# A change to a kernel

A Trainium2 kernel in raw Bass for eight cores. Each change is traced through the code before it is run; then its result is given, and at the end why.

## The inputs

From the reference program:

~~~python
kernel_name = 'mk_seq_preln_d1_jaxref_1024_a85ac7'
def setup_inputs(seed: int = 0):
    np.random.seed(seed)
    _w = jnp.asarray
    def _L0_attn_setup():
        import jax, jax.numpy as jnp
        import numpy as np
        N_HEAD = 16
        key = jax.random.key(seed)
        ks = jax.random.split(key, 5)
        B, T, C = (4, 1024, 1024)
        d = C // N_HEAD
        x = jax.random.normal(ks[0], (B, T, C), dtype=jnp.float32)
        w_attn = jax.random.normal(ks[1], (C, 3 * C), dtype=jnp.float32) * 0.02
        w_proj = jax.random.normal(ks[2], (C, C), dtype=jnp.float32) * 0.02
        embk = 0.02 * jax.random.normal(ks[3], (T, d), dtype=jnp.float32)
        embv = 0.02 * jax.random.normal(ks[4], (T, d), dtype=jnp.float32)
        return {'x': x, 'w_attn': w_attn, 'w_proj': w_proj, 'embk': embk, 'embv': embv}
    _L0_attn_in = _L0_attn_setup()
    def _L0_ffn_setup():
        import jax, jax.numpy as jnp
        import numpy as np
        B, S, D, H, E = (4, 2048, 1024, 2048, 8)
        key = jax.random.key(seed)
        ks = jax.random.split(key, 8)
        scale = 0.02
        return {'x': jax.random.normal(ks[0], (B, S, D), dtype=jnp.float32), 'Wr': jax.random.normal(ks[1], (D, E), dtype=jnp.float32) * scale, 'br': jnp.zeros((E,), dtype=jnp.float32), 'W1': jax.random.normal(ks[2], (E, D, H), dtype=jnp.float32) * scale, 'b1': jnp.zeros((E, H), dtype=jnp.float32), 'W2': jax.random.normal(ks[3], (E, H, D), dtype=jnp.float32) * scale, 'b2': jnp.zeros((E, D), dtype=jnp.float32)}
    _L0_ffn_in = _L0_ffn_setup()
    _d = {
        "L0_attn_x": _L0_attn_in["x"],
        "L0_attn_w_attn": _L0_attn_in["w_attn"],
        "L0_attn_w_proj": _L0_attn_in["w_proj"],
        "L0_attn_embk": _L0_attn_in["embk"],
        "L0_attn_embv": _L0_attn_in["embv"],
        "L0_ffn_Wr": _L0_ffn_in["Wr"],
        "L0_ffn_br": _L0_ffn_in["br"],
        "L0_ffn_W1": _L0_ffn_in["W1"],
        "L0_ffn_b1": _L0_ffn_in["b1"],
        "L0_ffn_W2": _L0_ffn_in["W2"],
        "L0_ffn_b2": _L0_ffn_in["b2"],
    }
    _x0 = _d["L0_attn_x"]
    _d["L0_attn_x"] = jax.random.normal(jax.random.fold_in(jax.random.key(seed), 1), (8, 2048, 1024), dtype=_x0.dtype)
    del _x0
    return _d
~~~

## The kernel

This version passes the check below. Parts that the changes do not touch are left out, as marked.

~~~python
import numpy as np
import ml_dtypes
import concourse.bass as bass
import concourse.mybir as mybir
from concourse.bass_utils import run_bass_kernel_spmd
from concourse.bass import AP
from contextlib import ExitStack
F32 = mybir.dt.float32
U32 = mybir.dt.uint32
I32 = mybir.dt.int32
BF16 = mybir.dt.bfloat16
AF = mybir.ActivationFunctionType
ALU = mybir.AluOpType
AXX = mybir.AxisListType.X
T = 2048
C = 1024
NT = 16
HD = 2048
NE = 8
NEGBIG = -1.0e30
NV = 256
NU = 128
ND = 1024
NK = 1152
WR = 1280
PAD = 384
NSLOT = 8
R_AHEAD = 10
Y_LAG = 8
NB = 15
NA = 8
XW = 1040
OUT = 1 << 20
NCONST = 13 * 16
NCROW = 8 + 7 + 64 + NB
WP = 4
class Ring:
    def __init__(self, size):
        self.at = {}
        self.uses = [0] * size
        self.n = 0
    def take(self, key):
        k = self.n % len(self.uses)
        self.n += 1
        self.at[key] = (k, self.uses[k])
        self.uses[k] += 1
def first_key(i):
    return max(0, (i - 8) * 128)
def chunks(n):
    return [(c, min(c + 512, n)) for c in range(0, n, 512)]
def projection_order():
    order = [("xtr", t, 0) for t in range(4)]
    for g in range(4):
        groups = [("q", g, p) for p in range(8)] + [("k", g, p) for p in range(8)] + [("v", g, s) for s in range(8)]
        for n, group in enumerate(groups):
            order.append(group)
            if g < 3 and n in (3, 8, 13, 18):
                order.append(("xtr", 4 * g + 4 + (n - 3) // 5, 0))
    return order
def distances(i):
    return min(i + 1, 8) * 128
def attention_order():
    order = [("r", v, c) for v in range(R_AHEAD) for c in range(len(chunks(distances(v // 16))))]
    order += [("rw", u, 0) for u in range(R_AHEAD // 2)] + [("rd", 0, 0), ("rd", 1, 0)]
    pending = None
    for n in range(NV + Y_LAG + 20):
        keys = range(len(chunks((n // 16 + 1) * 128)) if n < NV else 0)
        ahead = range(len(chunks(distances((n + R_AHEAD) // 16))) if n + R_AHEAD < NV else 0)
        groups = range((n - 2) // 128 + 1 if 0 <= n - 2 < NV else 0)
        for c in range(4):
            if c in keys:
                order.append(("qk", n, c))
            if c in ahead:
                order.append(("r", n + R_AHEAD, c))
            if c == 0 and 0 <= n - 1 < NV:
                order.append(("exp", n - 1, 0))
            if c in groups:
                order.append(("t", (n - 2, c), 0))
                if pending:
                    order.append(("av", pending, 0))
                pending = (n - 2, c)
        if n == NV + 2:
            order.append(("av", pending, 0))
        w = n - Y_LAG
        if 0 <= w < NV:
            order.append(("yrel", w, 0))
            if w % 8 == 7:
                order.append(("ys", w // 16, w % 16 // 8))
        if n % 2 == 1:
            if n + R_AHEAD < NV:
                order.append(("rw", (n + R_AHEAD) // 2, 0))
        else:
            m = n // 2
            if m + 2 < NU:
                order.append(("rd", m + 2, 0))
            if 0 <= m - 1 < NU:
                order.append(("pw", m - 1, 0))
            if 0 <= m - 2 < NU:
                order.append(("bt", m - 2, 0))
        i, e = divmod(n - Y_LAG - 15, 16)
        if 0 <= i < NT:
            if e == 0:
                order.append(("xl", i, 0))
            elif e == 2:
                order += [("yt", i, 0), ("proj", i, 0)]
            elif e == 4:
                order += [("nsc", i, 0), ("norm", i, 0), ("xst", i, 0)]
            elif e == 6:
                order.append(("xt", i, 0))
            elif e == 8:
                order.append(("lg", i, 0))
    return order
def build():
    nc = bass.Bass("TRN2", target_bir_lowering=False)
    x_in = nc.dram_tensor("x", [T, C], F32, kind="ExternalInput").ap()
    w_attn = nc.dram_tensor("w_attn", [C, 3 * C], F32, kind="ExternalInput").ap()
    w_proj = nc.dram_tensor("w_proj", [C, C], F32, kind="ExternalInput").ap()
    ekr_in = nc.dram_tensor("ekr", [64, ND], F32, kind="ExternalInput").ap()
    evr_in = nc.dram_tensor("evr", [ND, 64], F32, kind="ExternalInput").ap()
    wr_in = nc.dram_tensor("wr", [128, 64], F32, kind="ExternalInput").ap()
    br_in = nc.dram_tensor("br", [1, NE], F32, kind="ExternalInput").ap()
    w1_in = nc.dram_tensor("w1", [NE * 128, 8 * HD], F32, kind="ExternalInput").ap()
    b1_in = nc.dram_tensor("b1", [NE * 128, 16], F32, kind="ExternalInput").ap()
    w2_in = nc.dram_tensor("w2", [NE * 128, 16 * C], F32, kind="ExternalInput").ap()
    b2_in = nc.dram_tensor("b2", [NE, C], F32, kind="ExternalInput").ap()
    eye_bf = nc.dram_tensor("eye_bf", [128, 128], BF16, kind="ExternalInput").ap()
    crow_in = nc.dram_tensor("crow", [1, NCROW], F32, kind="ExternalInput").ap()
    pcol_in = nc.dram_tensor("pcol", [128, 2], F32, kind="ExternalInput").ap()
    tokid_in = nc.dram_tensor("tokid", [128, NT], I32, kind="ExternalInput").ap()
    upper_in = nc.dram_tensor("upper", [128, 128], BF16, kind="ExternalInput").ap()
    y_out = nc.dram_tensor("y", [T, C], F32, kind="ExternalOutput").ap()
    xs_w = nc.dram_tensor("xs", [NB * 256, XW // 2], I32, kind="Internal").ap()
    xs = xs_w.bitcast(BF16)
    btab = nc.dram_tensor("btab", [40, C], BF16, kind="Internal").ap()
    x_spill = nc.dram_tensor("x_spill", [T, C], F32, kind="Internal").ap()
    rs = nc.dram_tensor("rs", [NSLOT * 2 * 128, WR], BF16, kind="Internal").ap()
    bm = nc.dram_tensor("bm", [NSLOT * 2 * 128, WR], BF16, kind="Internal").ap()
# ... lines 138 to 162 left out
    with ExitStack() as gctx:
        E = gctx.enter_context
        def sem(name):
            return E(nc.semaphore(name))
        eye_sb = E(nc.sbuf_tensor("eye_sb", [128, 128], BF16))
        upper_sb = E(nc.sbuf_tensor("upper_sb", [128, 128], BF16))
        onesm_sb = E(nc.sbuf_tensor("onesm_sb", [128, 128], BF16))
        crow_sb = E(nc.sbuf_tensor("crow_sb", [128, NCROW], F32))
        pcol_sb = E(nc.sbuf_tensor("pcol_sb", [128, 2], F32))
        tokid_sb = E(nc.sbuf_tensor("tokid_sb", [128, NT], I32))
        br_sb = E(nc.sbuf_tensor("br_sb", [128, NE], F32))
        wr_sb = E(nc.sbuf_tensor("wr_sb", [128, 64], BF16))
        ekr_sb = E(nc.sbuf_tensor("ekr_sb", [128, ND], BF16))
        evf_sb = E(nc.sbuf_tensor("evf_sb", [128, 64], F32))
        st_sb = E(nc.sbuf_tensor("st_sb", [128, 64], F32))
        cst_sb = E(nc.sbuf_tensor("cst_sb", [128, 8], F32))
        mx_sb = E(nc.sbuf_tensor("mx_sb", [128, 2 * 16], F32))
        sum_sb = E(nc.sbuf_tensor("sum_sb", [128, 2 * 16], F32))
        ysc_sb = E(nc.sbuf_tensor("ysc_sb", [128, 2 * 16], F32))
        lg_sb = E(nc.sbuf_tensor("lg_sb", [128, 128], F32))
        xt_sb = E(nc.sbuf_tensor("xt_sb", [128, 2 * C], F32))
# ... lines 184 to 200 left out
        s_tab = sem("s_tab")
        s_exp = sem("s_exp")
        s_pw = [sem(f"s_pw{k}") for k in range(4)]
        s_bt = [sem(f"s_bt{k}") for k in range(3)]
        s_av = sem("s_av")
        s_yr = sem("s_yr")
        s_ysd = sem("s_ysd")
        s_ys = sem("s_ys")
        s_wp = sem("s_wp")
        s_xq = [sem(f"s_xq{k}") for k in range(2)]
        s_spill = [sem(f"s_spill{k}") for k in range(2)]
        s_xn2 = sem("s_xn2")
        s_btab = sem("s_btab")
        s_bst = sem("s_bst")
        s_bld = sem("s_bld")
        s_rt = sem("s_rt")
        s_rexp = sem("s_rexp")
        s_rank = sem("s_rank")
        s_scat = sem("s_scat")
        s_wf = [sem(f"s_wf{k}") for k in range(2)]
        s_w1 = [sem(f"s_w1{k}") for k in range(2)]
        s_w2 = [sem(f"s_w2{k}") for k in range(2)]
        s_b1 = [sem(f"s_b1{k}") for k in range(2)]
        s_xb = [sem(f"s_xb{k}") for k in range(3)]
        s_meta = [sem(f"s_meta{k}") for k in range(4)]
        s_xg = [sem(f"s_xg{k}") for k in range(3)]
        s_h = sem("s_h")
        s_relu = sem("s_relu")
        s_o = sem("s_o")
        s_ev = sem("s_ev")
        s_y = [sem(f"s_y{k}") for k in range(3)]
        with ExitStack() as actx:
            A = actx.enter_context
            q_sb = A(nc.sbuf_tensor("q_sb", [128, NT * XW], BF16))
            pt_sb = A(nc.sbuf_tensor("pt_sb", [128, 3 * 1024], BF16))
            neg_sb = A(nc.sbuf_tensor("neg_sb", [128, 128], BF16))
            evr_sb = A(nc.sbuf_tensor("evr_sb", [128, 8 * 64], BF16))
            gap_sb = A(nc.sbuf_tensor("gap_sb", [128, 128], BF16))
            k_sb = A(nc.sbuf_tensor("k_sb", [128, 8 * T], BF16))
            v_sb = A(nc.sbuf_tensor("v_sb", [128, 16 * C], BF16))
            with ExitStack() as p1:
                B = p1.enter_context
                xnT = B(nc.sbuf_tensor("xnT", [128, 2 * 8 * 512], BF16))
                wqkv_sb = B(nc.sbuf_tensor("wqkv_sb", [128, 8 * 3072], BF16))
                xn_sb = B(nc.sbuf_tensor("xn_sb", [128, 2 * C], BF16))
                zero_sb = B(nc.sbuf_tensor("zero_sb", [128, WR // 2], BF16))
                fill_sb = B(nc.sbuf_tensor("fill_sb", [128, XW], BF16))
                btab_sb = B(nc.sbuf_tensor("btab_sb", [40, C], BF16))
                bt32_sb = B(nc.sbuf_tensor("bt32_sb", [40, C], F32))
            rel_sb = A(nc.sbuf_tensor("rel_sb", [128, 6 * (PAD + NK)], BF16))
            prv_sb = A(nc.sbuf_tensor("prv_sb", [128, 4 * ND], BF16))
            p_sb = A(nc.sbuf_tensor("p_sb", [128, 2 * 2 * T], BF16))
            bt_sb = A(nc.sbuf_tensor("bt_sb", [128, 6 * ND], BF16))
            s_sb = A(nc.sbuf_tensor("s_sb", [128, 2 * T], F32))
            wproj_sb = A(nc.sbuf_tensor("wproj_sb", [128, 8 * C], BF16))
            y_sb = A(nc.sbuf_tensor("y_sb", [128, C], BF16))
            yT_sb = A(nc.sbuf_tensor("yT_sb", [128, C], BF16))
            ps_s = [A(nc.psum_tensor(f"ps_s{k}", [128, 512], F32)) for k in range(4)]
            ps_t = [A(nc.psum_tensor(f"ps_t{k}", [128, 1024], BF16)) for k in range(2)]
            ps_y = [A(nc.psum_tensor(f"ps_y{k}", [128, 512], F32)) for k in range(2)]
        with ExitStack() as fctx:
            A = fctx.enter_context
            hT_sb = A(nc.sbuf_tensor("hT_sb", [128, 2 * 4096], BF16))
            xg_sb = A(nc.sbuf_tensor("xg_sb", [128, 3 * 2 * C], F32))
            w_sb = A(nc.sbuf_tensor("w_sb", [128, 2 * 32768], BF16))
            ohx_sb = A(nc.sbuf_tensor("ohx_sb", [40, NB * 128], BF16))
            bias_sb = A(nc.sbuf_tensor("bias_sb", [40, C], BF16))
            b1_sb = A(nc.sbuf_tensor("b1_sb", [128, 2 * 16], F32))
            xb_sb = A(nc.sbuf_tensor("xb_sb", [128, 3 * 2 * C], BF16))
            meta_sb = A(nc.sbuf_tensor("meta_sb", [128, 4 * 4], I32))
            d_sb = A(nc.sbuf_tensor("d_sb", [128, 128], F32))
            pr_sb = A(nc.sbuf_tensor("pr_sb", [128, 128], F32))
            oh_sb = A(nc.sbuf_tensor("oh_sb", [128, 128], BF16))
            r16_sb = A(nc.sbuf_tensor("r16_sb", [128, 5 * 16], F32))
            r8_sb = A(nc.sbuf_tensor("r8_sb", [128, 4 * 8], F32))
            cmp_sb = A(nc.sbuf_tensor("cmp_sb", [128, 8 * 23], F32))
            eb_sb = A(nc.sbuf_tensor("eb_sb", [128, 3 * NB], F32))
            pos_sb = A(nc.sbuf_tensor("pos_sb", [128, NT], U32))
            widx_sb = A(nc.sbuf_tensor("widx_sb", [128, NB], U32))
        steps = [(n % 2) * NA + n // 2 for n in range(NB)]
        last_group = max(grp_no, key=grp_no.get)
        N_MS = 10
        N_NEG = NSLOT * 2 * 16
        q_f = q_sb[:].bitcast(F32).tensor
        q_i = q_sb[:].bitcast(I32).tensor
        def xt(i):
            return xt_sb[:, (i % 2) * C:(i % 2 + 1) * C]
        def xn(i):
            return xn_sb[:, (i % 2) * C:(i % 2 + 1) * C]
        ekr32 = v_sb[:, 0:2 * ND].bitcast(F32)
        evr32 = v_sb[:, 2 * ND:2 * ND + 1024].bitcast(F32)
        def xn2(i):
            return q_sb[:, i * XW:i * XW + C]
        def qT(v):
            i, h = divmod(v, 16)
            return q_sb[64 * (h % 2):64 * (h % 2) + 64, i * XW + h // 2 * 128:i * XW + (h // 2 + 1) * 128]
        def kT(v, a, b):
            h = v % 16
            return k_sb[64 * (h % 2):64 * (h % 2) + 64, h // 2 * T + a:h // 2 * T + b]
        def rel(v, a, b):
            o = v % 6 * (PAD + NK) + PAD
            return rel_sb[:, o + a:o + b]
        def prv(v, a, b):
            o = v % 4 * ND
            return prv_sb[:, o + a:o + b]
        def pw(v, a, b):
            o = v % 4 * T
            return p_sb[:, o + a:o + b]
        def bt(v):
            o = v % 6 * ND
            return bt_sb[:, o:o + ND]
        def sums(v):
            o = v // 16 % 2 * 16 + v % 16
            return sum_sb[:, o:o + 1]
        def neg_max(v, n):
            o = v % 4 * 8 + n
            return mx_sb[:, o:o + 1]
        def key_chunks(v):
            return chunks((v // 16 + 1) * 128)
        def count(u, ring, by=16):
            return by * (u // ring + 1)
        def w1(q, k0, k1):
            return w_sb[:, q * 32768 + k0 * HD:q * 32768 + k1 * HD]
        def w2(q, m0, m1):
            return w_sb[:, q * 32768 + 16384 + m0 * C:q * 32768 + 16384 + m1 * C]
        def xb(n):
            return xb_sb[:, (n % 3) * 2 * C:(n % 3 + 1) * 2 * C]
        def hT(n, m):
            return hT_sb[:, (n % 2) * 4096 + m * 256:(n % 2) * 4096 + (m + 1) * 256]
        def xg(n, half):
            o = (n % 3 * 2 + half) * C
            return xg_sb[:, o:o + C]
        def meta_gate(n, half):
            o = (n % 4 * 2 + half) * 2
            return meta_sb[:, o:o + 1].bitcast(F32)
        def meta_token(n, half):
            o = (n % 4 * 2 + half) * 2
            return meta_sb[:, o + 1:o + 2].bitcast(U32)
        def per_tile(t):
            return t.rearrange("p (i e) -> p i e", e=8)
        def spread_e(t16):
            return AP(t16.tensor, t16.offset, [t16.ap[0], [1, NT], [0, 8]])
        def spread_i(t8):
            return AP(t8.tensor, t8.offset, [t8.ap[0], [0, NT], [1, 8]])
        iota8 = crow_sb[:, 0:8]
        thr7 = crow_sb[:, 8:15]
        low88 = crow_sb[:, 15:79]
        bidx = crow_sb[:, 79:79 + NB]
        mx16, sum16, gate16, v16, pos16 = [r16_sb[:, k * 16:(k + 1) * 16] for k in range(5)]
        nb8, end8, s8, n8 = [r8_sb[:, k * 8:(k + 1) * 8] for k in range(4)]
        eb, same, wf = [eb_sb[:, k * NB:(k + 1) * NB] for k in range(3)]
        ps_rank = ps_y[1]
        ps_o = [ps_t[0][:].bitcast(F32), ps_t[1][:].bitcast(F32), ps_y[0][:], ps_y[1][:]]
        def bank_done(eng, key):
            k, use = bank_of[key]
            eng.wait_ge(s_free[k], use + 1)
        def bank_ready(eng, key):
            k, use = bank_of[key]
            eng.wait_ge(s_full[k], use + 1)
            return k
        def tbank_ready(eng, key):
            k, use = tbanks.at[key]
            eng.wait_ge(s_tfull[k], use + 1)
            return k
        def first_stage_over(eng):
            bank_ready(eng, ("v", 3, 7))
            eng.wait_ge(s_neg, 2 * N_NEG)
            eng.wait_ge(s_zero, N_NEG)
            eng.wait_ge(s_xsz, 16 * 2 * NB)
            eng.wait_ge(s_bst, 16)
        def sync_prog(sp):
# ... lines 372 to 382 left out
            sp.wait_ge(s_fill, 2)
            for b in range(2 * NB):
                sp.dma_start(out=xs_w[b * 128:(b + 1) * 128, :], in_=fill_sb[:].bitcast(I32)).then_inc(s_xsz, 16)
            for kind, u, b in stage2:
                i = u // 8 if kind in ("rw", "rd", "pw", "bt") else u
                if kind in ("rw", "rd", "pw", "bt"):
                    lo, n = first_key(i), (i + 1) * 128
                    nn, nd = n - lo, distances(i)
                    slot = (u % NSLOT) * 2 * 128 * WR
                    dram_skew = [[WR - 1, 128], [128 * WR, 2], [1, nn]]
                if kind == "rw":
                    for v in (2 * u, 2 * u + 1):
                        for c in range(len(chunks(nd))):
                            bank_done(sp, ("r", v, c))
                    if u >= NSLOT:
                        sp.wait_ge(s_rd[(u - NSLOT) % 3], count(u - NSLOT, 3))
                    sp.dma_start(out=AP(rs.tensor, slot + 128 + ND - nd, [[WR, 128], [128 * WR, 2], [1, nd]]),
                                 in_=AP(prv_sb[:].tensor, (u % 2) * 2 * ND, [[4 * ND, 128], [ND, 2], [1, nd]])
                                 ).then_inc(s_rw[u % 4], 16)
                elif kind == "rd":
                    sp.wait_ge(s_rw[u % 4], count(u, 4))
                    if u == 0:
                        sp.wait_ge(s_neg, 2 * N_NEG)
# ... lines 406 to 411 left out
                elif kind == "pw":
                    sp.wait_ge(s_exp, 2 * u + 2)
                    if u == 0:
                        sp.wait_ge(s_zero, N_NEG)
                    if u >= NSLOT:
                        sp.wait_ge(s_bt[(u - NSLOT) % 3], count(u - NSLOT, 3, 32))
                    sp.dma_start(out=AP(bm.tensor, slot + WR - 1 - nn, dram_skew),
                                 in_=AP(p_sb[:].tensor, (u % 2) * 2 * T + lo, [[4 * T, 128], [T, 2], [1, nn]])
                                 ).then_inc(s_pw[u % 4], 16)
                elif kind == "bt":
                    sp.wait_ge(s_pw[u % 4], count(u, 4))
                    if u >= 3:
                        sp.wait_ge(s_yr, 2 * u - 4)
                    for hh in range(2):
                        row = ((u % NSLOT) * 2 + hh) * 128
# ... lines 427 to 441 left out
            sp.wait_ge(s_scat, 16 * NT)
            for n, b in enumerate(steps):
                if n >= 4:
                    sp.wait_ge(s_y[(n - 4) % 3], 32 * ((n - 4) // 3 + 1))
# ... lines 446 to 455 left out
            for k in range(3):
                sp.wait_ge(s_y[k], 32 * ((NB - k + 2) // 3))
        def scalar_prog(act):
            act.wait_ge(s_ms, N_MS)
            def norm_scale(n):
                o = (n % 2) * 32
                act.wait_ge(s_st, 3 * (n + 1))
                act.activation(st_sb[:, o + 16:o + 17], st_sb[:, o + 14:o + 15], AF.Ln, bias=cst_sb[:, 0:1]).then_inc(s_rs, 1)
                act.wait_ge(s_rs, 2 * n + 1)
                act.activation(st_sb[:, o + 15:o + 16], st_sb[:, o + 16:o + 17], AF.Exp, bias=cst_sb[:, 2:3],
                               scale=cst_sb[:, 1:2]).then_inc(s_rs, 1)
# ... lines 467 to 487 left out
            for kind, u, b in stage2:
                if kind == "r":
                    if u == 0 and b == 0:
                        first_stage_over(act)
                    elif u >= 4 and u % 2 == 0 and b == 0:
                        act.wait_ge(s_rw[(u // 2 - 2) % 4], count(u // 2 - 2, 4))
                    a, e = chunks(distances(u // 16))[b]
                    k = bank_ready(act, ("r", u, b))
                    act.copy(prv(u, a, e), ps_s[k][:, 0:e - a]).then_inc(s_free[k], 1)
                elif kind == "exp":
                    i = u // 16
                    last = len(key_chunks(u)) - 1
                    if u >= 4:
                        act.wait_ge(s_pw[(u // 2 - 2) % 4], count(u // 2 - 2, 4))
                        tbank_ready(act, ("t", (u - 4, (u - 4) // 128)))
                    if u % 16 == 0 and i >= 2:
# ... lines 504 to 506 left out
                    act.activation(pw(u, 0, n), s_sb[:, u % 2 * T:u % 2 * T + n], AF.Exp, bias=neg_max(u, last),
                                   scale=-1.0, accum_out=sums(u)).then_inc(s_exp, 1)
                elif kind == "t" and grp_no[u] % 3 == 2:
                    copy_group(act, act.copy, u)
# ... lines 511 to 533 left out
        def copy_group(eng, copy, key):
            n = grp_no[key]
            v, g = key
            w = min(8, v // 16 + 1 - 8 * g) * 128
            k = tbank_ready(eng, ("t", key))
            if n >= 3:
                eng.wait_ge(s_av, n - 2)
            copy(pt_sb[:, (n % 3) * 1024:(n % 3) * 1024 + w], ps_t[k][:, 0:w]).then_inc(s_tfree[k], 1)
        def vector_prog(dve):
# ... lines 543 to 555 left out
            def norm_stats(n, src):
                o = (n % 2) * 32
                dve.bn_stats(st_sb[:, o:o + 6], src[:, 0:512]).then_inc(s_st, 1)
                dve.bn_stats(st_sb[:, o + 6:o + 12], src[:, 512:1024]).then_inc(s_st, 1)
                dve.wait_ge(s_st, 3 * n + 2)
                dve.bn_aggr(st_sb[:, o + 13:o + 15], st_sb[:, o:o + 12]).then_inc(s_st, 1)
            def norm_tile(t):
                o = (t % 2) * 32
                dve.wait_ge(s_x[t % 2], 16 * (t // 2 + 1))
                norm_stats(t, xt(t))
                dve.wait_ge(s_rs, 2 * t + 2)
                if t >= 2:
                    tbank_ready(dve, ("xtr", t - 2))
                dve.tensor_scalar(xn(t), xt(t), st_sb[:, o + 13:o + 14], st_sb[:, o + 15:o + 16],
                                  ALU.subtract, ALU.mult).then_inc(s_xn, 1)
            ev_last = AP(evf_sb[:].tensor, 0, [[64, 128], [0, 8], [1, 64]])
            norm_tile(0)
            for kind, g, p in stage1:
                if kind == "xtr" and g + 1 < NT:
                    norm_tile(g + 1)
                    if g == 3:
# ... lines 577 to 580 left out
                elif kind == "v":
                    k = bank_ready(dve, (kind, g, p))
                    o = (4 * g + p // 2) * C + (p % 2) * 512
                    if g == 0 and p == 0:
                        dve.wait_ge(s_tab, 2)
                    dve.tensor_tensor(v_sb[:, o:o + 512].rearrange("p (h d) -> p h d", d=64),
# ... lines 587 to 590 left out
            for kind, u, b in stage2:
                if kind == "qk":
# ... lines 593 to 595 left out
                    if b == 0:
                        dve.wait_ge(s_rd[u // 2 % 3], count(u // 2, 3))
                        if u >= 2:
                            dve.wait_ge(s_exp, u - 1)
                        else:
                            dve.wait_ge(s_tab, 3)
                    else:
                        bank_done(dve, ("qk", u, b - 1))
                    k = bank_ready(dve, ("qk", u, b))
                    if e <= lo:
                        zero = rel(u, -1, 0)
                        bias = AP(zero.tensor, zero.offset, [zero.ap[0], [0, e - a]])
                    else:
                        bias = rel(u, a - lo, e - lo)
                    dve.tensor_tensor_reduce(s_sb[:, u % 2 * T + a:u % 2 * T + e], ps_s[k][:, 0:e - a], bias, -1.0,
                                             3.0e38 if b == 0 else neg_max(u, b - 1), ALU.add, ALU.min,
                                             neg_max(u, b)).then_inc(s_free[k], 1)
                elif kind == "t" and grp_no[u] % 3 != 2:
                    copy_group(dve, dve.tensor_copy, u)
                elif kind == "ys":
                    i = u
                    tot = sum_sb[:, (i % 2) * 16 + 8 * b:(i % 2) * 16 + 8 * b + 8]
                    inv = ysc_sb[:, b * 16:b * 16 + 8]
                    dve.wait_ge(s_yr, 16 * i + 8 * b + 8)
                    if i >= 1:
                        tbank_ready(dve, ("yt", i - 1))
# ... lines 622 to 655 left out
            dve.wait_ge(s_rt, 5)
            dve.tensor_tensor(per_tile(oh_sb[:]), spread_i(iota8), spread_e(v16), ALU.is_equal).then_inc(s_rt, 1)
            dve.wait_ge(s_rexp, 1)
            dve.tensor_reduce(sum16, per_tile(pr_sb[:]), axis=AXX, op=ALU.add).then_inc(s_rt, 1)
# ... lines 660 to 688 left out
            dve.wait_ge(s_rt, 20)
            dve.tensor_reduce(pos16, per_tile(lg_sb[:]), axis=AXX, op=ALU.add).then_inc(s_rt, 1)
            dve.wait_ge(s_rt, 21)
            dve.tensor_copy(pos_sb[:], pos16).then_inc(s_rt, 1)
            ind = cmp_sb[:, 0:7 * NB].rearrange("p (b e) -> p b e", e=7)
            dve.tensor_tensor(ind, AP(end8.tensor, end8.offset, [end8.ap[0], [0, NB], [1, 7]]),
                              AP(bidx.tensor, bidx.offset, [bidx.ap[0], [1, NB], [0, 7]]), ALU.is_le).then_inc(s_rt, 1)
            dve.wait_ge(s_rt, 23)
            dve.tensor_reduce(eb, ind, axis=AXX, op=ALU.add).then_inc(s_rt, 1)
            dve.memset(same, 0.0).then_inc(s_rt, 1)
            dve.wait_ge(s_rt, 25)
            dve.tensor_tensor(same[:, 1:NA], eb[:, 1:NA], eb[:, 0:NA - 1], ALU.is_equal).then_inc(s_rt, 1)
            dve.tensor_tensor(same[:, NA + 1:NB], eb[:, NA + 1:NB], eb[:, NA:NB - 1], ALU.is_equal).then_inc(s_rt, 1)
            dve.wait_ge(s_rt, 27)
            dve.tensor_scalar(wf, same, float(OUT), pcol_sb[:, 0:1], ALU.mult, ALU.add).then_inc(s_rt, 1)
            dve.wait_ge(s_rt, 28)
            dve.scalar_tensor_tensor(widx_sb[:], eb, 128.0, wf, ALU.mult, ALU.add).then_inc(s_rt, 1)
            dve.tensor_scalar(ohx_sb[:].rearrange("p (b t) -> p b t", t=128),
                              AP(eb.tensor, eb.offset, [[3 * NB, 40], [1, NB], [0, 128]]),
                              pcol_sb[0:40, 1:2], None, ALU.is_equal).then_inc(s_rt, 1)
            for n in range(NB):
                dve.wait_ge(s_xg[n % 3], 32 * (n // 3 + 1))
                for half in range(2):
                    for dc in range(2):
                        dve.wait_ge(s_o, 4 * n + 2 * half + dc + 1)
# ... lines 714 to 716 left out
        def tensor_prog(pe):
            def bank_free(key):
                k, use = bank_of[key]
                if use > 0:
                    pe.wait_ge(s_free[k], use)
                return k
            def tbank_free(key):
                k, use = tbanks.at[key]
                if use > 0:
                    pe.wait_ge(s_tfree[k], use)
                return k
            def transposes(key, src, n):
                k = tbank_free(key)
                for cb in range(n):
                    ins = pe.transpose(ps_t[k][:, cb * 128:(cb + 1) * 128], src[:, cb * 128:(cb + 1) * 128], eye_sb[:])
                ins.then_inc(s_tfull[k], 1)
            pe.wait_ge(s_const, NCONST)
            for kind, g, p in stage1:
# ... lines 735 to 738 left out
                if p == 0:
                    pe.wait_ge(s_wq["qkv".index(kind)], 128)
                if kind == "q" and p == 0:
                    for t in range(4 * g, 4 * g + 4):
                        tk, use = tbanks.at[("xtr", t)]
                        pe.wait_ge(s_tfree[tk], use + 1)
                k = bank_free((kind, g, p))
                for kk in range(8):
                    xcol = (g % 2) * 4096 + kk * 512
                    if kind == "v":
                        ins = pe.matmul(ps_s[k][:], xnT[:, xcol + (p // 2) * 128:xcol + (p // 2 + 1) * 128],
                                        wqkv_sb[:, kk * 3072 + 2 * C + (p % 2) * 512:kk * 3072 + 2 * C + (p % 2 + 1) * 512],
                                        start=(kk == 0), stop=(kk == 7))
                    else:
                        wcol = kk * 3072 + (C if kind == "k" else 0) + p * 128
                        ins = pe.matmul(ps_s[k][:], wqkv_sb[:, wcol:wcol + 128], xnT[:, xcol:xcol + 512],
                                        start=(kk == 0), stop=(kk == 7))
# ... lines 756 to 760 left out
            for kind, u, b in stage2:
# ... lines 762 to 772 left out
                elif kind == "t":
                    v, g = u
                    pe.wait_ge(s_exp, v + 1)
                    transposes(("t", u), pw(v, g * 1024, (g + 1) * 1024), min(8, v // 16 + 1 - 8 * g))
                elif kind == "av":
# ... lines 778 to 780 left out
                    pe.wait_ge(s_tfree[tk], use + 1)
                    opens = h % 8 == 0 and g == 0
                    if opens and i >= 1:
                        pe.wait_ge(s_ys, 2 * (i - 1) + h // 8 + 1)
                    o = (grp_no[u] % 3) * 1024
                    for j in range(min(8, i + 1 - 8 * g)):
                        col = (8 * g + j) * C + h * 64
                        ins = pe.matmul(ps_y[h // 8][:, (h % 8) * 64:(h % 8 + 1) * 64], pt_sb[:, o + j * 128:o + (j + 1) * 128],
                                        v_sb[:, col:col + 64], start=(opens and j == 0), stop=False, skip_group_check=True)
                    ins.then_inc(s_av, 1)
                elif kind == "yrel":
                    i, h = divmod(u, 16)
                    nt = distances(i) // 128
                    pe.wait_ge(s_bt[u // 2 % 3], count(u // 2, 3, 32))
                    for j in range(nt):
                        ins = pe.matmul(ps_y[h // 8][:, (h % 8) * 64:(h % 8 + 1) * 64], bt(u)[:, j * 128:(j + 1) * 128],
                                        evr_sb[:, (8 - nt + j) * 64:(9 - nt + j) * 64], start=False,
                                        stop=(h % 8 == 7 and j == nt - 1), skip_group_check=True)
                    ins.then_inc(s_yr, 1)
                elif kind == "yt":
                    pe.wait_ge(s_ys, 2 * u + 2)
# ... lines 802 to 819 left out
                    pe.wait_ge(s_tfree[tk], use + 1)
                    k = bank_free(("lg", u))
                    for kk in range(8):
                        ins = pe.matmul(ps_s[k][:, 0:8], yT_sb[:, kk * 128:(kk + 1) * 128], wr_sb[:, kk * 8:(kk + 1) * 8],
                                        start=(kk == 0), stop=(kk == 7))
                    ins.then_inc(s_full[k], 1)
            pe.wait_ge(s_rt, 6)
            pe.matmul(ps_rank[:, 0:128], upper_sb[:], oh_sb[:], start=True, stop=False, skip_group_check=True)
            for d in range(1, 17):
                ins = pe.matmul(ps_rank[:, d * 8:136], onesm_sb[:], oh_sb[:, 0:(17 - d) * 8],
                                start=False, stop=(d == 16), skip_group_check=True)
            ins.then_inc(s_rank, 1)
            def onehot(n):
                b = steps[n]
                return ohx_sb[:, b * 128:(b + 1) * 128]
            def second(n):
                q = n % 2
                if n == 0:
                    pe.wait_ge(s_wf[1], 16 * WP)
                else:
                    pe.wait_ge(s_w2[q], 16 * WP * ((n + 1) // 2))
                pe.wait_ge(s_relu, 16 * n + 16)
                for half in range(2):
                    for dc in range(2):
                        if n >= 1:
                            pe.wait_ge(s_ev, 4 * (n - 1) + 2 * half + dc + 1)
                        for m in range(16):
                            pe.matmul(ps_o[2 * half + dc], hT(n, m)[:, half * 128:(half + 1) * 128],
                                      w2(q, m, m + 1)[:, dc * 512:(dc + 1) * 512], start=(m == 0), stop=False)
                        pe.matmul(ps_o[2 * half + dc], onehot(n), bias_sb[:, dc * 512:(dc + 1) * 512],
                                  start=False, stop=True).then_inc(s_o, 1)
            pe.wait_ge(s_rt, 30)
            pe.wait_ge(s_bld, 16)
            for k in range(2):
                pe.wait_ge(s_free[k], banks.uses[k])
                pe.wait_ge(s_free[2 + k], rbanks.uses[k])
            for n in range(NB):
                q = n % 2
                if n == 0:
                    pe.wait_ge(s_wf[0], 16 * WP)
                else:
                    pe.wait_ge(s_w1[q], 16 * WP * ((n + 1) // 2))
                pe.wait_ge(s_xb[n % 3], 32 * (n // 3 + 1))
                for m in range(16):
                    if m % 2 == 0 and 16 * n + m >= 8:
                        pe.wait_ge(s_relu, 16 * n + m - 6)
                    for kk in range(8):
                        ins = pe.matmul(ps_s[m // 2 % 4][:, m % 2 * 256:m % 2 * 256 + 256],
                                        w1(q, kk, kk + 1)[:, m * 128:(m + 1) * 128],
                                        xb(n)[:, kk * 256:(kk + 1) * 256], start=(kk == 0), stop=(kk == 7))
                    ins.then_inc(s_h, 1)
                if n >= 1:
                    second(n - 1)
            second(NB - 1)
        def gpsimd_prog(gp):
            gp.dma_start(out=eye_sb[:], in_=eye_bf).then_inc(s_const, 16)
            gp.dma_start(out=ekr32[0:64, :], in_=ekr_in).then_inc(s_const, 16)
            gp.dma_start(out=ekr32[64:128, :], in_=ekr_in).then_inc(s_const, 16)
            for j in range(3):
# ... lines 879 to 881 left out
                if j == 0:
# ... lines 883 to 888 left out
                    gp.dma_start(out=tokid_sb[:], in_=tokid_in).then_inc(s_const, 16)
                    gp.dma_start(out=br_sb[:], in_=AP(br_in.tensor, 0, [[0, 128], [1, NE]])).then_inc(s_const, 16)
                    gp.dma_start(out=wr_sb[:], in_=wr_in).then_inc(s_const, 16)
                    for r in (0, 32):
# ... lines 893 to 895 left out
            gp.wait_ge(s_const, NCONST)
            gp.tensor_copy(btab_sb[0:8, :], bt32_sb[0:8, :]).then_inc(s_btab, 1)
            gp.tensor_copy(btab_sb[32:40, :], bt32_sb[32:40, :]).then_inc(s_btab, 1)
            gp.wait_ge(s_btab, 3)
            gp.tensor_tensor(bt32_sb[32:40, :], bt32_sb[32:40, :], btab_sb[32:40, :], ALU.subtract).then_inc(s_btab, 1)
            gp.wait_ge(s_btab, 4)
            gp.tensor_copy(btab_sb[32:40, :], bt32_sb[32:40, :]).then_inc(s_btab, 1)
            gp.wait_ge(s_btab, 5)
            gp.dma_start(out=btab, in_=btab_sb[:]).then_inc(s_bst, 16)
            first_stage_over(gp)
            for k in range(8):
                gp.dma_start(out=wproj_sb[:, k * C:(k + 1) * C], in_=w_proj[k * 128:(k + 1) * 128, :]).then_inc(s_wp, 16)
            bank_ready(gp, ("qk", NV - 1, len(key_chunks(NV - 1)) - 1))
            for k in range(WP):
                gp.dma_start(out=w1(0, 8 // WP * k, 8 // WP * (k + 1)), in_=w1_in[0:128, 16384 // WP * k:16384 // WP * (k + 1)]
                             ).then_inc(s_wf[0], 16)
            gp.wait_ge(s_av, len(grp_no))
            for k in range(WP):
                gp.dma_start(out=w2(0, 16 // WP * k, 16 // WP * (k + 1)), in_=w2_in[0:128, 16384 // WP * k:16384 // WP * (k + 1)]
                             ).then_inc(s_wf[1], 16)
            reg_sorted = gp.to_reg(NB * 256 - 1)
            reg_expert = gp.to_reg(NE * 128 - 1)
            reg_token = gp.to_reg(T - 1)
            gp.wait_ge(s_xsz, 16 * 2 * NB)
            gp.wait_ge(s_rt, 22)
            for i in range(NT):
                gp.indirect_dma_start(xs_w, bass.IndirectOffsetOnAxis(pos_sb[:, i:i + 1], 0),
                                      q_sb[:, i * XW:(i + 1) * XW].bitcast(I32), None,
                                      bounds_check=reg_sorted, oob_is_err=False).then_inc(s_scat, 16)
            def weights1(n):
                b = steps[n]
                for k in range(WP):
                    gp.indirect_dma_start(w1(n % 2, 8 // WP * k, 8 // WP * (k + 1)), None, w1_in,
                                          bass.IndirectOffsetOnAxis(widx_sb[:, b:b + 1], 0), element_offset=16384 // WP * k,
                                          bounds_check=reg_expert, oob_is_err=False).then_inc(s_w1[n % 2], 16)
            def weights2(n):
                b = steps[n]
                for k in range(WP):
                    gp.indirect_dma_start(w2(n % 2, 16 // WP * k, 16 // WP * (k + 1)), None, w2_in,
                                          bass.IndirectOffsetOnAxis(widx_sb[:, b:b + 1], 0), element_offset=16384 // WP * k,
                                          bounds_check=reg_expert, oob_is_err=False).then_inc(s_w2[n % 2], 16)
            def biases1(n):
                b = steps[n]
                gp.indirect_dma_start(b1_sb[:, n % 2 * 16:n % 2 * 16 + 16], None, b1_in,
                                      bass.IndirectOffsetOnAxis(widx_sb[:, b:b + 1], 0),
                                      bounds_check=reg_expert, oob_is_err=False).then_inc(s_b1[n % 2], 16)
            def rows_out(n):
                for half in range(2):
                    gp.wait_ge(s_ev, 4 * n + 2 * half + 2)
                    gp.indirect_dma_start(y_out, bass.IndirectOffsetOnAxis(meta_token(n, half), 0), xg(n, half), None,
                                          bounds_check=reg_token, oob_is_err=False).then_inc(s_y[n % 3], 16)
            gp.wait_ge(s_rt, 29)
            biases1(0)
            biases1(1)
            weights1(1)
            weights2(1)
            gp.wait_ge(s_scat, 16 * NT)
            for k in range(2):
                gp.wait_ge(s_spill[k], 16 * NT // 2)
            for n in range(NB):
                gp.wait_ge(s_meta[n % 4], 32 * (n // 4 + 1))
                if n >= 3:
                    gp.wait_ge(s_y[n % 3], 32 * (n // 3))
                for half in range(2):
                    gp.indirect_dma_start(xg(n, half), None, x_spill, bass.IndirectOffsetOnAxis(meta_token(n, half), 0),
                                          bounds_check=reg_token, oob_is_err=False).then_inc(s_xg[n % 3], 16)
                if n + 2 < NB:
                    gp.wait_ge(s_h, 16 * (n + 1))
                    weights1(n + 2)
                    gp.wait_ge(s_relu, 16 * (n + 1))
                    biases1(n + 2)
                if n >= 1:
                    if n + 1 < NB:
                        gp.wait_ge(s_o, 4 * n)
                        weights2(n + 1)
                    rows_out(n - 1)
            rows_out(NB - 1)
        with nc.Block() as block:
            block.sync(sync_prog)
# ... lines 975 to 980 left out
def _host_consts():
    bf = ml_dtypes.bfloat16
    eye = np.eye(128, dtype=np.float32).astype(bf)
    crow = np.concatenate([np.arange(8) - 8, 256 * np.arange(1, 8), np.tril(np.ones((8, 8))).reshape(-1),
                           np.arange(NB)]).astype(np.float32)[None]
    pcol = np.stack([np.arange(128), np.full(128, -1)], axis=1).astype(np.float32)
    pcol[0:8, 1] = np.arange(8)
    pcol[32:40, 1] = np.arange(8)
    tokid = (np.arange(NT)[None] * 128 + np.arange(128)[:, None]).astype(np.int32)
    upper = np.triu(np.ones((128, 128), dtype=np.float32), 1).astype(bf)
    return dict(eye_bf=eye, crow=crow, pcol=pcol, tokid=tokid, upper=upper)
def by_partition(w, n):
    w = np.asarray(w, dtype=np.float32)
    return np.ascontiguousarray(w.reshape(w.shape[0], n, 128, w.shape[2]).transpose(0, 2, 1, 3).reshape(w.shape[0] * 128, -1))
_BUILD_CACHE = {}
def _get_nc():
    if "nc" not in _BUILD_CACHE:
        _BUILD_CACHE["nc"] = build()
    return _BUILD_CACHE["nc"]
def kernel(L0_attn_x, L0_attn_w_attn, L0_attn_w_proj, L0_attn_embk, L0_attn_embv,
# ... lines 1001 to 1006 left out
    wr = by_partition(np.asarray(L0_ffn_Wr)[None], C // 128)
    br = np.ascontiguousarray(np.asarray(L0_ffn_br, dtype=np.float32).reshape(1, NE))
    w1 = by_partition(L0_ffn_W1, C // 128)
    b1 = by_partition(np.asarray(L0_ffn_b1)[:, :, None], HD // 128)
    w2 = by_partition(L0_ffn_W2, HD // 128)
    b2 = np.ascontiguousarray(np.asarray(L0_ffn_b2, dtype=np.float32))
    far_first = ND - 1 - np.arange(ND)
# ... lines 1014 to 1016 left out
    common = dict(w_attn=w_attn, w_proj=w_proj, ekr=ekr, evr=evr,
                  wr=wr, br=br, w1=w1, b1=b1, w2=w2, b2=b2,
                  **_host_consts())
    in_maps = [dict(common, x=np.ascontiguousarray(x[b])) for b in range(8)]
# ... lines 1021 to 1023 left out
~~~

## The check

Each version is built for the chip and then run in the instruction-level simulator with its race detector on. The run must end, and the outputs must be finite and agree with the reference within bounds. A version can fail by a data race, a semaphore race, a deadlock, NaN or inf, wrong values, a read of memory that it has not written, or a refusal by the build. The simulator fills memory that was never written with NaN and refuses most reads of bytes that still belong to an earlier tile. The race detector takes semaphore waits and drains, with what follows from them, as order. Queue order serves between TensorE's matmuls and transposes, except in the row-tile case below; on another engine it does not order a compute instruction's write after an earlier compute instruction's read, whatever the distance. It also counts as data races, when nothing orders them, two engines on one PSUM bank and 32-partition quadrant, reads included; two matmuls from different row tiles of one tiling mode into one bank and quadrant; and two Pool instructions in which different Q7 cores both read or both write the same 16 partitions, the cores being counted from each operand's start partition. A wait on an engine's compute instruction covers its earlier compute instructions. Most reads of SBUF or PSUM bytes last written under another tensor's name are refused, padding included.

## Change 1, to the kernel above

~~~diff
--- before.py
+++ after.py
@@ -25,7 +25,7 @@
 WR = 1280
 PAD = 384
 NSLOT = 8
-R_AHEAD = 10
+R_AHEAD = 9
 Y_LAG = 8
 NB = 15
 NA = 8
@@ -34,6 +34,7 @@
 NCONST = 13 * 16
 NCROW = 8 + 7 + 64 + NB
 WP = 4
+FP = 16
 class Ring:
     def __init__(self, size):
         self.at = {}
@@ -86,13 +87,12 @@
             order.append(("yrel", w, 0))
             if w % 8 == 7:
                 order.append(("ys", w // 16, w % 16 // 8))
-        if n % 2 == 1:
-            if n + R_AHEAD < NV:
-                order.append(("rw", (n + R_AHEAD) // 2, 0))
-        else:
+        if n % 2 == 0:
             m = n // 2
             if m + 2 < NU:
                 order.append(("rd", m + 2, 0))
+            if n + R_AHEAD < NV:
+                order.append(("rw", (n + R_AHEAD) // 2, 0))
             if 0 <= m - 1 < NU:
                 order.append(("pw", m - 1, 0))
             if 0 <= m - 2 < NU:
@@ -217,7 +217,7 @@
         s_rexp = sem("s_rexp")
         s_rank = sem("s_rank")
         s_scat = sem("s_scat")
-        s_wf = [sem(f"s_wf{k}") for k in range(2)]
+        s_wf = [sem(f"s_wf{k}") for k in range(4)]
         s_w1 = [sem(f"s_w1{k}") for k in range(2)]
         s_w2 = [sem(f"s_w2{k}") for k in range(2)]
         s_b1 = [sem(f"s_b1{k}") for k in range(2)]
@@ -249,9 +249,9 @@
                 bt32_sb = B(nc.sbuf_tensor("bt32_sb", [40, C], F32))
             rel_sb = A(nc.sbuf_tensor("rel_sb", [128, 6 * (PAD + NK)], BF16))
             prv_sb = A(nc.sbuf_tensor("prv_sb", [128, 4 * ND], BF16))
+            s_sb = A(nc.sbuf_tensor("s_sb", [128, 2 * T], F32))
             p_sb = A(nc.sbuf_tensor("p_sb", [128, 2 * 2 * T], BF16))
             bt_sb = A(nc.sbuf_tensor("bt_sb", [128, 6 * ND], BF16))
-            s_sb = A(nc.sbuf_tensor("s_sb", [128, 2 * T], F32))
             wproj_sb = A(nc.sbuf_tensor("wproj_sb", [128, 8 * C], BF16))
             y_sb = A(nc.sbuf_tensor("y_sb", [128, C], BF16))
             yT_sb = A(nc.sbuf_tensor("yT_sb", [128, C], BF16))
@@ -277,7 +277,7 @@
             eb_sb = A(nc.sbuf_tensor("eb_sb", [128, 3 * NB], F32))
             pos_sb = A(nc.sbuf_tensor("pos_sb", [128, NT], U32))
             widx_sb = A(nc.sbuf_tensor("widx_sb", [128, NB], U32))
-        steps = [(n % 2) * NA + n // 2 for n in range(NB)]
+        steps = [n // 2 if n % 2 == 0 else NB - 1 - n // 2 for n in range(NB)]
         last_group = max(grp_no, key=grp_no.get)
         N_MS = 10
         N_NEG = NSLOT * 2 * 16
@@ -698,7 +698,7 @@
             dve.memset(same, 0.0).then_inc(s_rt, 1)
             dve.wait_ge(s_rt, 25)
             dve.tensor_tensor(same[:, 1:NA], eb[:, 1:NA], eb[:, 0:NA - 1], ALU.is_equal).then_inc(s_rt, 1)
-            dve.tensor_tensor(same[:, NA + 1:NB], eb[:, NA + 1:NB], eb[:, NA:NB - 1], ALU.is_equal).then_inc(s_rt, 1)
+            dve.tensor_tensor(same[:, NA:NB - 1], eb[:, NA:NB - 1], eb[:, NA + 1:NB], ALU.is_equal).then_inc(s_rt, 1)
             dve.wait_ge(s_rt, 27)
             dve.tensor_scalar(wf, same, float(OUT), pcol_sb[:, 0:1], ALU.mult, ALU.add).then_inc(s_rt, 1)
             dve.wait_ge(s_rt, 28)
@@ -834,10 +834,10 @@
                 return ohx_sb[:, b * 128:(b + 1) * 128]
             def second(n):
                 q = n % 2
-                if n == 0:
-                    pe.wait_ge(s_wf[1], 16 * WP)
+                if n < 2:
+                    pe.wait_ge(s_wf[2 * n + 1], 16 * FP)
                 else:
-                    pe.wait_ge(s_w2[q], 16 * WP * ((n + 1) // 2))
+                    pe.wait_ge(s_w2[q], 16 * WP * (n // 2))
                 pe.wait_ge(s_relu, 16 * n + 16)
                 for half in range(2):
                     for dc in range(2):
@@ -855,10 +855,10 @@
                 pe.wait_ge(s_free[2 + k], rbanks.uses[k])
             for n in range(NB):
                 q = n % 2
-                if n == 0:
-                    pe.wait_ge(s_wf[0], 16 * WP)
+                if n < 2:
+                    pe.wait_ge(s_wf[2 * n], 16 * FP)
                 else:
-                    pe.wait_ge(s_w1[q], 16 * WP * ((n + 1) // 2))
+                    pe.wait_ge(s_w1[q], 16 * WP * (n // 2))
                 pe.wait_ge(s_xb[n % 3], 32 * (n // 3 + 1))
                 for m in range(16):
                     if m % 2 == 0 and 16 * n + m >= 8:
@@ -905,14 +905,25 @@
             first_stage_over(gp)
             for k in range(8):
                 gp.dma_start(out=wproj_sb[:, k * C:(k + 1) * C], in_=w_proj[k * 128:(k + 1) * 128, :]).then_inc(s_wp, 16)
+            def first_weights(j, e):
+                w_in, cols = (w1_in, w1(j // 2, 0, 8)) if j % 2 == 0 else (w2_in, w2(j // 2, 0, 16))
+                for k in range(FP):
+                    if k >= 4:
+                        gp.wait_ge(s_wf[j], 16 * (k - 3))
+                    if j == 3 and k == FP - 8:
+                        for m in range(4):
+                            gp.wait_ge(s_pw[m], count(NU - 4 + m, 4))
+                    if j == 3 and k == FP - 4:
+                        gp.wait_ge(s_yr, NV)
+                    w = 16384 // FP
+                    gp.dma_start(out=cols[:, k * w:(k + 1) * w], in_=w_in[e * 128:(e + 1) * 128, k * w:(k + 1) * w]
+                                 ).then_inc(s_wf[j], 16)
             bank_ready(gp, ("qk", NV - 1, len(key_chunks(NV - 1)) - 1))
-            for k in range(WP):
-                gp.dma_start(out=w1(0, 8 // WP * k, 8 // WP * (k + 1)), in_=w1_in[0:128, 16384 // WP * k:16384 // WP * (k + 1)]
-                             ).then_inc(s_wf[0], 16)
+            first_weights(0, 0)
             gp.wait_ge(s_av, len(grp_no))
-            for k in range(WP):
-                gp.dma_start(out=w2(0, 16 // WP * k, 16 // WP * (k + 1)), in_=w2_in[0:128, 16384 // WP * k:16384 // WP * (k + 1)]
-                             ).then_inc(s_wf[1], 16)
+            first_weights(1, 0)
+            gp.wait_ge(s_exp, NV)
+            first_weights(2, NE - 1)
             reg_sorted = gp.to_reg(NB * 256 - 1)
             reg_expert = gp.to_reg(NE * 128 - 1)
             reg_token = gp.to_reg(T - 1)
@@ -947,8 +958,7 @@
             gp.wait_ge(s_rt, 29)
             biases1(0)
             biases1(1)
-            weights1(1)
-            weights2(1)
+            first_weights(3, NE - 1)
             gp.wait_ge(s_scat, 16 * NT)
             for k in range(2):
                 gp.wait_ge(s_spill[k], 16 * NT // 2)
~~~

### Trace

1. Hunks.
   - `R_AHEAD` 10→9 and `FP = 16`.
   - `rw` moves from odd `n` to even `n`, after `rd` (`rs`, `prv_sb`, `s_rw`, `s_rd`).
   - `s_wf` has four semaphores.
   - `s_sb` is allocated before `p_sb` and `bt_sb`.
   - `steps` walks 0,14,1,13,…, and `same` for the upper half compares with the next block.
   - `second` and the first-matmul loop wait on `s_wf[0..3]`, then on `16 * WP * (n // 2)`.
   - `first_weights(j, e)` loads four weight halves in 16 pieces, with throttle waits on `s_wf[j]`; `weights1(1)` and `weights2(1)` go.

2. Order of `rw`. The prologue gives r(0..8), rw(0..3), rd(0), rd(1). At n=0: r(9), rd(2), rw(4). rw(4) needs r(8) and r(9), both present. At even n the index is n/2+4. The last is n=246, giving 127 with r(255) at the same n. Every pair 0..127 is stored once.

3. Can ScalarE and the sync queue block each other? r(u), u even, waits for rw(u/2-2). At odd n, u=n+9, so it needs rw((n+5)/2), issued at step n-3. That store needs r(n+6), which comes at step n-3 as well. The rd ahead of it needs only the earlier store rw((n+1)/2) in the printed part. For n=1, r(10) needs rw(3) from the prologue; for n=3, r(12) needs rw(4) from n=0. Some rd waits are left out; on the printed lines no cycle forms.

4. DRAM slots and rings. rw(m+4) waits for rd(m-4). Both rd(m-1) and rd(m+2) use the same `s_rd`. qk of pair m-4 waited for that read in full, and the slot reuse of `rel` separates the reads if the omitted rd lines carry that wait. `s_rw`: rd(u) is at step u-2 and rw(u+4) at step u, and r(2u+4) waited for rw(u) before r(2u+8) could be copied. The levels on `s_rw` stay distinct.

5. Layout, bytes from the end of `v_sb`: `rel_sb` 0–18432, `prv_sb` to 26624, `s_sb` to 43008, `p_sb` to 59392, `bt_sb` to 71680. The total is unchanged. hT plus xg is 16384+24576=40960, equal to q+pt+neg+evr+gap (33280+6144+256+1024+256), so `w_sb` begins at `k_sb`. Hence w1(0)=`k_sb`, w2(0)=`v_sb`, w1(1)=0–32768 and w2(1)=32768–65536.

6. Early tenants. `bt_sb` now lies over the end of `wqkv_sb`, `xn_sb`, `zero_sb` and part of `fill_sb`. Its first DMA follows `s_pw`, hence an exp, hence `first_stage_over(act)`, which covers `s_zero`, `s_xsz` and the last v group. `s_sb` lies within `wqkv_sb`; its first write follows the qk matmul, issued by TensorE after v(3,7), whose result is waited for. Both are ordered.

7. Late tenants. `ohx_sb` at 65536 lies over `bt_sb` slots 3–4. VectorE writes it after routing, having waited in `ys` for `s_yr` 256, so every yrel read is over. `bias_sb` lies over slots 4–5, and its load is among the omitted lines of sync_prog, so its wait cannot be read.

8. w1(1) is loaded after `gp.wait_ge(s_exp, NV)`. It overlays rel, prv and 6144 bytes of `s_sb`. All exps done means `s_sb` has been read, all qk done on VectorE, every rd waited for by qk, and every rw waited for by its rd. The prv copies precede the last exp on ScalarE, and the exp wait covers them. Ordered.

9. w2(1), pieces of 2048 bytes: k=0–4 over `s_sb`, 5–12 over `p_sb`, 13–15 over `bt_sb`. The `s_pw` waits are at k=8, yet pieces 5–7 already write `p_sb`. Is that a race? `first_weights(3, NE - 1)` stands after `gp.wait_ge(s_rt, 29)`. That count follows the routing of tile 15, its projection, `s_yr` 256, all `s_bt`, and so all `s_pw`. The exps and transposes precede too. The late waits are redundant, and pieces 5–7 are safe.

10. Steps and experts. Even n gives 0..7, odd n gives 14..8. `same[:, 8:14]` compares 8..13 with 9..14, the predecessor in that chain; `same[14]` stays 0. Block 14: only seven ends are counted; with at most 15 blocks in all, block 14 lies beyond the seventh end or belongs to expert 7, so eb=7 and loading expert 7 is right. Slot 0 keeps expert 0, as before the change.

11. An empty block 14 now comes at n=1, the first use of xg slot 1. If filler rows are skipped by the gather, those rows are never filled. A partial block early in the order raised this already, row by row, and the fill and epilogue lines that treat it are partly left out. No new kind of access is visible, though more rows are concerned.

12. Counts. weights1(2) is the first on `s_w1[0]`, and n=2 waits 64×1; n=3 waits 64×1 on slot 1; n=14 waits 64×7, from n=2,4,…,14. `s_w2` matches likewise. Operands: 1024 columns against 1024, rows e*128 to 1024 for e=7, a float32-to-bf16 cast issued from GpSimd, where the DMA skill page puts casts. Legal.

13. The throttle: `if k >= 4: gp.wait_ge(s_wf[j], 16 * (k - 3))`. For j=0, pieces 0,1,2,3 are issued at once, each adding 16 to `s_wf[0]`. At k=4 the wait is for 16. Which increments can meet it? The Trainium skill's DMA page says each transfer posts its count as up to 16 engines finish independently, and that two in-flight transfers on one semaphore can fill each other's count. With four outstanding, engines of pieces 1–3 can supply part of the 16 before piece 0 has landed. At k=5 the wait is for 32 with up to four outstanding; at k=15 for 192 while the possible total is 240.

14. Does queue order close step 13? All pieces leave one GpSimd queue, but the same skill page says completion there is not FIFO. No semaphore separates piece 0 from pieces 1–3. No data depends on these waits, since TensorE waits for the full 256, so values stay right. The ambiguity is in the wait itself, and it is met at the very first throttle, on every schedule. The printed rings elsewhere (`s_rw` four, `s_rd` three, `s_xg` three) keep in-flight transfers on separate semaphores; this loop does not.

15. Weighing. Layout, order, experts and final counts close on the printed lines, apart from the omitted `bias_sb` load. The outstanding fault is `s_wf[j]` at intermediate levels, which different DMA increments can meet. It comes first in `first_weights(0, 0)`. The forecast is a semaphore race; the remaining doubt is whether the detector treats same-queue increments as ordered.

Verdict before the run: it fails with a semaphore race (chance of passing: 42 in 100).

### Result

The version failed with a semaphore race.

~~~text
SemaphoreRace: Pool (I-24073) waits for semaphore $159 s_wf0 >= 16, which can be met by Pool (I-24069) (incremented it to 16) and also by Pool (I-24072) (incremented it to 64): on hardware the wait may pass after either.
~~~

## Trying a fix

Step 13 found this fault. I-24069 is piece 0, raising `s_wf0` to 16; I-24072 is piece 3, raising it to 64; I-24073 is the throttle at `k = 4`. Every throttle needs one transfer in flight per semaphore, so the pieces must rotate over four.

~~~diff
--- before.py
+++ after.py
@@ -836,5 +836,6 @@
                 q = n % 2
                 if n < 2:
-                    pe.wait_ge(s_wf[2 * n + 1], 16 * FP)
+                    for k in range(4):
+                        pe.wait_ge(s_wf[k], 4 * FP * (2 * n + 2))
                 else:
                     pe.wait_ge(s_w2[q], 16 * WP * (n // 2))
@@ -857,5 +858,6 @@
                 q = n % 2
                 if n < 2:
-                    pe.wait_ge(s_wf[2 * n], 16 * FP)
+                    for k in range(4):
+                        pe.wait_ge(s_wf[k], 4 * FP * (2 * n + 1))
                 else:
                     pe.wait_ge(s_w1[q], 16 * WP * (n // 2))
@@ -909,6 +911,7 @@
                 w_in, cols = (w1_in, w1(j // 2, 0, 8)) if j % 2 == 0 else (w2_in, w2(j // 2, 0, 16))
                 for k in range(FP):
-                    if k >= 4:
-                        gp.wait_ge(s_wf[j], 16 * (k - 3))
+                    t = j * FP + k
+                    if t >= 4:
+                        gp.wait_ge(s_wf[t % 4], 16 * (t // 4))
                     if j == 3 and k == FP - 8:
                         for m in range(4):
@@ -918,5 +921,5 @@
                     w = 16384 // FP
                     gp.dma_start(out=cols[:, k * w:(k + 1) * w], in_=w_in[e * 128:(e + 1) * 128, k * w:(k + 1) * w]
-                                 ).then_inc(s_wf[j], 16)
+                                 ).then_inc(s_wf[t % 4], 16)
             bank_ready(gp, ("qk", NV - 1, len(key_chunks(NV - 1)) - 1))
             first_weights(0, 0)
~~~

Each semaphore now has one piece in flight: piece `t` waits for piece `t - 4` in full. TensorE waits for 64, 128, 192 or 256 on all four; later increments follow the counted ones through the throttle waits. No semaphore is added. The risks are a hidden fault in the left-out `bias_sb` load, or in filler rows of block 14 now met at `n = 1`. The printed counts close, so passing is likelier than not. Chance of passing: 77 in 100.

The patched version passed the check.

The run confirms that four rotating semaphores close the throttle race; it was not run on a chip. The patch cures the fault, keeping four pieces in flight and the change's layout and order. It gives up one overlap: the first four pieces of a later half now wait for the last four of the half before. The try's "Every throttle needs one transfer in flight per semaphore" is too strict: a wait for the whole count of all transfers issued so far on a semaphore is safe with several in flight. Rotating over four is what lets a throttle wait for the oldest piece while three later ones stay in flight. The filler rows that the forecast feared raised no report. No run tested its hunks alone.

## Why change 1 failed

The rule that decides is in the message and in the DMA page of the Trainium skill: transfers in flight on one semaphore can fill each other's count, and one queue does not order completion.

Before the change no wait took part of the count. The `WP` pieces of a half were issued without a throttle, and TensorE waited for the whole `16 * WP`, which only all the pieces together can supply.

On a chip the early wait would only loosen the limit on outstanding loads. TensorE waits for `16 * FP`, the whole total, and step 9's buffer waits do not rest on the throttle, so the printed lines show no harm to values; not run on a chip.

The trace in hindsight. Steps 13 and 14 decided it, with piece 0 against pieces 1–3 and the right reason.

Two sentences are false. Step 13's "At k=5 the wait is for 32 with up to four outstanding" understates it: once the k=4 wait can pass on other pieces' counts, piece 0 may still be in flight beside pieces 1 to 4, so five can be. Step 14 counts `s_xg` among the rings that keep in-flight transfers on separate semaphores, but the two halves of one `n` both do `.then_inc(s_xg[n % 3], 16)`; that is safe because the wait, `32 * (n // 3 + 1)`, asks for both in full.

Steps 3, 4, 7 and 11 leaned on left-out lines. The patched version keeps those parts, so its pass settles them for the simulator. Step 15's doubt about same-queue increments is settled by the message: they are not ordered.

To carry over. When a change throttles DMAs by waiting for part of a semaphore's count, check whether several transfers on that semaphore are in flight at the wait; issue from one queue does not say whose increments meet it.
